# A change to a kernel

A Trainium2 kernel in Tile. Each change is traced through the code before it is run; then its result is given, and at the end why.

## The inputs

The reference program's inputs, by name, type and shape:

~~~text
x: float32 [625, 512]
src: int32 [20625]
dst: int32 [20625]
edge_type_4: int32 [20625]
edge_weight: float32 [20625]
L0_gnn_W_self: float32 [512, 512]
L0_gnn_b_self: float32 [512]
L0_gnn_W_rel: float32 [4, 512, 512]
L0_gnn_b_rel: float32 [4, 512]
L0_gnn_ln1_g: float32 [512]
L0_gnn_ln1_b: float32 [512]
L0_gnn_ln2_g: float32 [512]
L0_gnn_ln2_b: float32 [512]
L0_gnn_W_ffn1: float32 [512, 1024]
L0_gnn_b_ffn1: float32 [1024]
L0_gnn_W_ffn2: float32 [1024, 512]
L0_gnn_b_ffn2: float32 [512]
~~~

## The kernel

This version passes the check below.

~~~python
from contextlib import ExitStack
import math
import concourse.bass as bass
import concourse.tile as tile
from concourse import mybir
from concourse.masks import make_identity
from concourse._compat import with_exitstack
F32 = mybir.dt.float32
F32R = mybir.dt.float32r
I32 = mybir.dt.int32
BF16 = mybir.dt.bfloat16
AF = mybir.ActivationFunctionType
ALU = mybir.AluOpType
P = 128
def group_tiles(n_nodes, n_free, nodes):
    q = nodes / n_nodes
    return math.ceil((nodes + n_free * q + 5.0 * math.sqrt(n_free * q * (1.0 - q)) + 1.0) / P)
@with_exitstack
def gnn_layer(ctx, tc, x, edges, w_self, w_rel, w_ffn1, w_ffn2, rows_in, bf1_in, out, n_edges):
    nc = tc.nc
    N, D = out.shape
    R = w_rel.shape[0] // 32
    F = w_ffn1.shape[1]
    NT = -(-n_edges // P)
    NB = -(-N // P)
    NP = NB * P
    OFF = NP - N
    KD = D // P
    KF = F // P
    EPS = 1e-5
    GN = 30
    NG = -(-N // GN)
    KS = 32
    KJ = D // KS
    tiles = [group_tiles(N, n_edges - N, min(GN, N - g * GN)) for g in range(NG)]
    GT = tiles[0]
    t0 = [sum(tiles[:g]) for g in range(NG + 1)]
    T = t0[-1]
    FAR = 4096.0
    ENGINES = {mybir.EngineType.PE, mybir.EngineType.DVE, mybir.EngineType.Activation,
               mybir.EngineType.SP, mybir.EngineType.Pool}
    const = ctx.enter_context(tc.tile_pool(name="const", bufs=1))
    work = ctx.enter_context(tc.tile_pool(name="work", bufs=2))
    edge = ctx.enter_context(tc.tile_pool(name="edge", bufs=3))
    dram = ctx.enter_context(tc.tile_pool(name="dram", bufs=1, space=bass.MemoryType.DRAM))
    ps = ctx.enter_context(tc.tile_pool(name="ps", bufs=4, space=bass.MemoryType.PSUM))
    ps_acc = ctx.enter_context(tc.tile_pool(name="ps_acc", bufs=2, space=bass.MemoryType.PSUM))
    ps_agg = ctx.enter_context(tc.tile_pool(name="ps_agg", bufs=1, space=bass.MemoryType.PSUM))
    ps_one = ctx.enter_context(tc.tile_pool(name="ps_one", bufs=1, space=bass.MemoryType.PSUM))
    early_stack = ctx.enter_context(ExitStack())
    early = early_stack.enter_context(tc.tile_pool(name="early", bufs=1))
    xs = const.tile([P, NB, D], F32, name="xs")
    ed = const.tile([P, NT, 4], I32, name="ed")
    eg = const.tile([P, NG * GT, 4], I32, name="eg")
    wr_sb = const.tile([P, KJ, D], F32, name="wr_sb")
    brel = const.tile([R + 1, D], F32, name="brel")
    rows = const.tile([P, 5 * D], F32, name="rows")
    ws_sb = early.tile([P, KD, D], F32, name="ws_sb")
    bf1 = const.tile([P, KF], F32, name="bf1")
    w1_sb = const.tile([P, KD, F], F32, name="w1_sb")
    def load_x(b0, b1):
        nc.sync.dma_start(xs[:, b0:b1, :], x[b0 * P:b1 * P, :].rearrange("(b p) d -> p b d", p=P))
    def load_group(g, e0):
        nc.sync.dma_start(
            eg[:, t0[g]:t0[g + 1], :].rearrange("p t c -> p (t c)"),
            edges[bass.ds(e0, tiles[g] * P), :].rearrange("(p t) c -> p (t c)", p=P))
    load_x(0, 1)
    load_x(1, 3)
    load_x(3, NB)
    nc.sync.dma_start(ed, edges[0:NT * P, :].rearrange("(p t) c -> p t c", p=P))
    load_group(0, 0)
    nc.sync.dma_start(ws_sb, w_self.rearrange("(k p) n -> p k n", p=P))
    nc.sync.dma_start(brel, rows_in[:, 0:(R + 1) * D].rearrange("o (r d) -> (o r) d", r=R + 1))
    nc.sync.dma_start(bf1, bf1_in)
    g1_bc, b1_bc, g2_bc, b2_bc, bf2_bc = (rows[:, i * D:(i + 1) * D] for i in range(5))
    ident = const.tile([P, P], F32, name="ident")
    make_identity(nc, ident)
    ones = const.tile([P, 1], F32, name="ones")
    nc.vector.memset(ones, 1.0)
    half = const.tile([P, 1], F32, name="half")
    nc.vector.memset(half, -0.5)
    rs_col = const.tile([P, 1], F32, name="rs_col")
    nc.vector.memset(rs_col, -8192.0)
    key_row = const.tile([P, P], F32, name="key_row")
    nc.gpsimd.iota(key_row, pattern=[[1, P]], base=0, channel_multiplier=0,
                   allow_small_or_imprecise_dtypes=True)
    base_row = const.tile([P, NG * GT], F32, name="base_row")
    nc.gpsimd.iota(base_row, pattern=[[GN, NG], [0, GT]], base=0, channel_multiplier=0,
                   allow_small_or_imprecise_dtypes=True)
    def variance(in_, name):
        st = work.tile([P, 6], F32, tag="bn", name=f"st_{name}")
        nc.vector.bn_stats(st, in_)
        mv = work.tile([P, 2], F32, tag="mv", name=f"mv_{name}", bufs=6)
        nc.vector.bn_aggr(mv, st)
        t = work.tile([P, 3], F32, tag="rs", name=f"rs_{name}", bufs=6)
        nc.vector.tensor_scalar(t[:, 0:1], mv[:, 1:2], EPS, None, op0=ALU.add)
        return mv[:, 0:1], t
    RS = -8192.0
    def rsqrt_scaled(t):
        v, y, a = (t[:, j:j + 1] for j in range(3))
        def newton(three):
            nc.vector.scalar_tensor_tensor(a, y, v, y, op0=ALU.mult, op1=ALU.mult)
            nc.vector.scalar_tensor_tensor(y, a, three, y, op0=ALU.subtract, op1=ALU.mult)
        def first():
            nc.vector.tensor_scalar(y.bitcast(I32), v.bitcast(I32), 1, None, op0=ALU.logical_shift_right)
            nc.vector.tensor_scalar(y.bitcast(I32), y.bitcast(I32), -1.0, float(0x5F3759DF),
                                    op0=ALU.mult, op1=ALU.add)
            newton(3.0)
        def second():
            newton(12.0)
            newton(768.0)
        return first, second
    def rsqrt_pow(t, scale):
        v, y = t[:, 0:1], t[:, 1:2]
        nc.gpsimd.tensor_tensor(y, v, half, op=ALU.pow)
        if scale:
            nc.gpsimd.tensor_tensor(y, y, rs_col, op=ALU.mult)
        return y
    def norm_steps(name, in_, g_bc, add, out_, pool_pow):
        box = {}
        def stats():
            box["mean"], box["t"] = variance(in_(), name)
            if pool_pow:
                rsqrt_pow(box["t"], True)
            else:
                box["halves"] = rsqrt_scaled(box["t"])
        def scaled():
            box["a"] = work.tile([P, D], F32, tag="hn", name=f"a_{name}")
            nc.vector.scalar_tensor_tensor(box["a"], in_(), box["mean"], g_bc, op0=ALU.subtract, op1=ALU.mult)
        def end():
            nc.vector.scalar_tensor_tensor(out_(), box["a"], box["t"][:, 1:2], add, op0=ALU.mult, op1=ALU.add)
        if pool_pow:
            return [stats, scaled, end]
        return [stats, lambda: box["halves"][0](), lambda: box["halves"][1](), scaled, end]
    def transposed(dest, in_, name):
        p = ps.tile([P, KD, P], F32, tag="ps", name=f"tp_{name}")
        for k in range(KD):
            nc.tensor.transpose(p[:, k, :], in_[:, k * P:(k + 1) * P], ident)
        nc.scalar.copy(dest, p)
    def store_block(to, i, rows_):
        if i > 0:
            nc.sync.dma_start(to[i * P - OFF:(i + 1) * P - OFF, :], rows_)
            return
        whole = (P - OFF) // 16 * 16
        nc.sync.dma_start(to[0:whole, :], rows_[OFF:OFF + whole])
        nc.sync.dma_start(to[whole:P - OFF, :], rows_[OFF + whole:])
    z = const.tile([P, NB, D], F32, name="z")
    hT = early.tile([P, KD, NP], F32, name="hT")
    h_dram = dram.tile([N, D], F32, name="h_dram")
    z_kept = dram.tile([NP, D], F32, name="z_kept")
    def pre_norm(i, mean, t):
        rstd = rsqrt_pow(t, False)
        nb_ = work.tile([P, 1], F32, tag="nb", name=f"nb_{i}", bufs=4)
        nc.vector.tensor_scalar(nb_, mean, rstd, -1.0, op0=ALU.mult, op1=ALU.mult)
        nc.scalar.activation(z[:, i, :], xs[:, i, :], AF.Relu, bias=nb_, scale=rstd)
        store_block(h_dram, i, z[:, i, :])
    def self_part(i):
        p = ps.tile([P, D], F32, tag="ps", name=f"pz_{i}")
        for k in range(KD):
            nc.tensor.matmul(p, hT[:, k, i * P:(i + 1) * P], ws_sb[:, k, :],
                             start=(k == 0), stop=(k == KD - 1))
        nc.vector.tensor_add(z[:, i, :], p, z[:, i, :])
    begin = const.tile([1, NG], I32, name="begin")
    def count_below():
        dst = early.tile([P, NT], F32, name="dst")
        nc.vector.tensor_copy(dst, ed[:, :, 1])
        lt = early.tile([P, NG, NT], BF16, name="lt")
        limits = base_row.rearrange("p (g t) -> p g t", t=GT)[:, :, 0:1]
        nc.vector.tensor_tensor(lt, dst.unsqueeze(1).to_broadcast([P, NG, NT]),
                                limits.to_broadcast([P, NG, NT]), op=ALU.is_lt)
        cnt = early.tile([P, NG], F32, name="cnt")
        nc.vector.reduce_sum(cnt, lt, axis=mybir.AxisListType.X)
        return cnt
    def begins(cnt):
        p = ps.tile([P, D], F32, tag="ps", name="pbegin")
        nc.tensor.matmul(p[0:1, :NG], ones, cnt, start=True, stop=True)
        nc.vector.tensor_copy(begin, p[0:1, :NG])
    def load_groups():
        for g in range(1, NG):
            load_group(g, nc.sync.value_load(begin[0:1, g:g + 1], min_val=0, max_val=n_edges))
    def later_loads():
        for j in range(KJ):
            yield lambda j=j: (wr_sb[:, j, :], w_rel[:, j * D:(j + 1) * D])
        for i in range(5):
            n0 = (R + 1 + i) * D
            yield lambda i=i, n0=n0: (rows[:, i * D:(i + 1) * D],
                                      bass.AP(tensor=rows_in.tensor, offset=rows_in.offset + n0, ap=[[0, P], [1, D]]))
        for k in range(KD):
            for n in range(0, F, D):
                yield lambda k=k, n=n: (w1_sb[:, k, n:n + D], w_ffn1[k * P:(k + 1) * P, n:n + D])
        for f in range(KF):
            yield lambda f=f: (w2_sb[:, f, :], w_ffn2[f * P:(f + 1) * P, :])
    fl = const.tile([P, 2, NG * GT], F32, name="fl")
    key = const.tile([P, NG * GT], F32, name="key")
    bad = const.tile([P, NG * GT], F32, name="bad")
    wgt = eg[:, :, 3].bitcast(F32)
    def edge_columns(ga, gb):
        s = slice(t0[ga], t0[gb])
        d0, typ = fl[:, 0, s], fl[:, 1, s]
        nc.vector.tensor_copy(fl[:, :, s], eg[:, s, 1:3].rearrange("p t c -> p c t"))
        nc.vector.tensor_sub(d0, d0, base_row[:, s])
        nc.vector.tensor_scalar(bad[:, s], d0, 0.0, None, op0=ALU.is_lt)
        nc.vector.scalar_tensor_tensor(bad[:, s], d0, GN - 0.5, bad[:, s], op0=ALU.is_gt, op1=ALU.add)
        nc.vector.scalar_tensor_tensor(key[:, s], typ, float(KS), d0, op0=ALU.mult, op1=ALU.add)
        nc.vector.scalar_tensor_tensor(key[:, s], bad[:, s], FAR, key[:, s], op0=ALU.mult, op1=ALU.add)
    n_out = const.tile([1, 1], I32, name="n_out")
    def count_outside():
        cnt = const.tile([P, 1], F32, name="n_bad")
        nc.vector.reduce_sum(cnt, bad[:, :T], axis=mybir.AxisListType.X)
        p = ps.tile([P, D], F32, tag="ps", name="pcnt")
        nc.tensor.matmul(p[0:1, 0:1], ones, cnt, start=True, stop=True)
        nc.vector.tensor_scalar(n_out, p[0:1, 0:1], -float(T * P - n_edges), None, op0=ALU.add)
    Q = R + 2
    rdeg = const.tile([P, NB], F32, name="rdeg")
    wsT = const.tile([R + 1, NP], F32, name="wsT")
    NS = (NG + 1) * GN
    sums_dram = dram.tile([Q, NS], F32, name="sums_dram")
    def weight_hots(ga, gb):
        a, b = t0[ga], t0[gb]
        n = b - a
        d0, typ, w = fl[:, 0, a:b], fl[:, 1, a:b], wgt[:, a:b]
        oc = early.tile([P, n, GN], BF16, tag="oc", name=f"oc_{ga}")
        nc.vector.tensor_tensor(oc, d0.unsqueeze(2).to_broadcast([P, n, GN]),
                                key_row[:, :GN].unsqueeze(1).to_broadcast([P, n, GN]), op=ALU.is_equal)
        w3 = early.tile([P, n, 3], BF16, tag="w3", name=f"w3_{ga}")
        rest = early.tile([P, n], F32, tag="rest", name=f"rest_{ga}")
        nc.vector.tensor_copy(w3[:, :, 0], w)
        nc.vector.tensor_sub(rest, w, w3[:, :, 0])
        nc.vector.tensor_copy(w3[:, :, 1], rest)
        nc.vector.tensor_sub(w3[:, :, 2], rest, w3[:, :, 1])
        th = early.tile([P, n, R], BF16, tag="th", name=f"th_{ga}")
        nc.vector.tensor_tensor(th, typ.unsqueeze(2).to_broadcast([P, n, R]),
                                key_row[:, :R].unsqueeze(1).to_broadcast([P, n, R]), op=ALU.is_equal)
        wt = early.tile([P, n, 3, R], BF16, tag="wt", name=f"wt_{ga}")
        nc.vector.tensor_tensor(wt, w3.unsqueeze(3).to_broadcast([P, n, 3, R]),
                                th.unsqueeze(2).to_broadcast([P, n, 3, R]), op=ALU.mult)
        return ga, gb, oc, wt
    def weight_sums(pw, ga, gb, oc, wt):
        for g in range(ga, gb):
            for t in range(t0[g], t0[g + 1]):
                nc.tensor.matmul(pw[:GN, g * 3 * R:(g + 1) * 3 * R], oc[:, t - t0[ga], :],
                                 wt[:, t - t0[ga]].rearrange("p q r -> p (q r)"),
                                 start=(t == t0[g]), stop=(t == t0[g + 1] - 1))
    def weight_end(pw):
        w3 = early.tile([GN, NG, 3, R], F32, name="w3_all")
        nc.vector.tensor_copy(w3, pw[:GN, :NG * 3 * R].rearrange("c (g q r) -> c g q r", q=3, r=R))
        dg = early.tile([GN, Q, NG + 1], F32, name="dg")
        nc.vector.memset(dg, 0.0)
        ws, deg = dg[:, 0:R, 1:], dg[:, R, 1:]
        nc.vector.tensor_add(w3[:, :, 1, :], w3[:, :, 1, :], w3[:, :, 2, :])
        nc.vector.tensor_add(ws, w3[:, :, 0, :].rearrange("c g r -> c r g"),
                             w3[:, :, 1, :].rearrange("c g r -> c r g"))
        nc.vector.reduce_sum(deg, ws.rearrange("c r g -> c g r"), axis=mybir.AxisListType.X)
        nc.vector.tensor_scalar(dg[:, R, :], dg[:, R, :], 1.0, None, op0=ALU.max)
        nc.vector.reciprocal(dg[:, R + 1, :], dg[:, R, :])
        nc.sync.dma_start(sums_dram.rearrange("q (g c) -> c q g", c=GN), dg)
        nc.sync.dma_start(wsT, sums_dram[0:R + 1, GN - OFF:GN - OFF + NP])
        nc.sync.dma_start(rdeg, sums_dram[R + 1, GN - OFF:GN - OFF + NP].rearrange("(b p) -> p b", p=P))
    def bias_part(b, wsT_b):
        p = ps.tile([P, D], F32, tag="ps", name=f"pb_{b}")
        nc.tensor.matmul(p, wsT_b, brel, start=True, stop=True)
        nc.vector.scalar_tensor_tensor(z[:, b, :], p, rdeg[:, b:b + 1], z[:, b, :], op0=ALU.mult, op1=ALU.add)
    def first_norm(b, agg, box, pool_pow=False):
        zi = z[:, b, :]
        def total():
            nc.vector.scalar_tensor_tensor(zi, agg[b], rdeg[:, b:b + 1], zi, op0=ALU.mult, op1=ALU.add)
        def x1():
            box["x1"] = work.tile([P, D], F32, tag="x1", name=f"x1_{b}")
            return box["x1"]
        return ([total] + norm_steps(f"z{b}", lambda: zi, g1_bc, b1_bc, x1, pool_pow)
                + [lambda: nc.vector.tensor_add(zi, box["x1"], bf2_bc)])
    def feed_forward(i, x1T, w2_sb, late, pool_pow=False):
        gT = late.tile([P, KF, P], F32, tag="gT", name=f"gT_{i}")
        po, box = [], {}
        def up(f):
            pu = ps.tile([P, D], F32, tag="ps", name=f"pu_{i}_{f}")
            for k in range(KD):
                nc.tensor.matmul(pu[:, :P], w1_sb[:, k, f * P:(f + 1) * P], x1T[:, k, :],
                                 start=(k == 0), stop=(k == KD - 1))
            nc.scalar.activation(gT[:, f, :], pu[:, :P], AF.Gelu, bias=bf1[:, f:f + 1])
        def down(f):
            if f == 0:
                po.append(ps.tile([P, D], F32, tag="ps", name=f"po_{i}"))
            for f_ in (f, f + 1):
                nc.tensor.matmul(po[0], gT[:, f_, :], w2_sb[:, f_, :],
                                 start=(f_ == 0), stop=(f_ == KF - 1))
        def second_sums():
            box["y"] = late.tile([P, D], F32, tag="y", name=f"y_{i}", bufs=2)
            nc.vector.tensor_add(box["y"], po[0], z[:, i, :])
        def o():
            box["o"] = late.tile([P, D], F32, tag="o", name=f"o_{i}", bufs=2)
            return box["o"]
        norm = norm_steps(f"y{i}", lambda: box["y"], g2_bc, xs[:, i, :], o, pool_pow)
        return ([lambda f=f: up(f) for f in range(KF)] + [lambda f=f: down(f) for f in range(0, KF, 2)]
                + [second_sums] + norm + [lambda: store_block(out, i, box["o"])])
    yT, acc, ohs, agg = {}, {}, {}, {}
    G = (GT + 1) // 2
    MS = 12
    AHEAD = 3
    DIRECT = 36
    def group_of(n):
        return (n - OFF) // GN
    def yT_of(b):
        if b not in yT:
            yT[b] = edge.tile([P, KJ, P], F32, tag="yT", name=f"yT_{b}", bufs=2)
            if b == 0:
                nc.gpsimd.memset(yT[b][:, :, :OFF], 0.0)
        return yT[b]
    ready = {}
    def edge_products(g, t):
        at = t - t0[g]
        ms = edge.tile([P, D], F32, tag="ms", name=f"ms_{t}", bufs=MS)
        nc.gpsimd.indirect_dma_start(out=ms, out_offset=None, in_=h_dram[:, :],
                                     in_offset=bass.IndirectOffsetOnAxis(ap=eg[:, t, 0:1], axis=0))
        if at % G == 0:
            n = min(G, tiles[g] - at)
            ohs[g] = edge.tile([P, G, P], F32R, tag="oh", name=f"oh_{t}", bufs=4)
            nc.vector.tensor_tensor(ohs[g][:, :n, :], key[:, t:t + n].unsqueeze(2).to_broadcast([P, n, P]),
                                    key_row.unsqueeze(1).to_broadcast([P, n, P]), op=ALU.is_equal)
        w = wgt[:, t:t + 1]
        whole = t < DIRECT and t % 2 == 1
        hi = edge.tile([P, D], F32 if whole else F32R, tag="hi", name=f"hi_{t}", bufs=AHEAD + 1)
        nc.scalar.activation(hi, ms, AF.Copy, scale=w)
        parts = [hi]
        if not whole:
            lo = edge.tile([P, D], F32R, tag="lo", name=f"lo_{t}", bufs=AHEAD + 1)
            nc.vector.scalar_tensor_tensor(lo, ms, w, hi.bitcast(F32), op0=ALU.mult, op1=ALU.subtract)
            parts.append(lo)
        ready[t] = whole, ohs[g][:, at % G, :], parts
    def edge_sums(g, t):
        at = t - t0[g]
        whole, oh, parts = ready.pop(t)
        if at == 0:
            acc[g] = ps_acc.tile([P, D], F32, tag="acc", name=f"acc{g}")
        for part in parts:
            nc.tensor.matmul(acc[g], oh.bitcast(F32) if whole else oh, part,
                             start=(at == 0 and part is parts[0]),
                             stop=(at == tiles[g] - 1 and part is parts[-1]))
        return at == tiles[g] - 1
    def turn(g):
        p = acc[g].rearrange("p (j c) -> p j c", c=KS)
        n0 = OFF + g * GN
        n1 = min(n0 + GN, NP)
        b0 = n0 // P
        if n0 + KS <= (b0 + 1) * P:
            nc.vector.transpose(yT_of(b0)[:, :, n0 - b0 * P:n0 - b0 * P + KS], p)
            return
        y = edge.tile([P, KJ, KS], F32, tag="turned", name=f"turned_{g}", bufs=1)
        nc.vector.transpose(y, p)
        for b in range(b0, (n1 - 1) // P + 1):
            a0, a1 = max(n0, b * P), min(n1, (b + 1) * P)
            nc.scalar.copy(yT_of(b)[:, :, a0 - b * P:a1 - b * P], y[:, :, a0 - n0:a1 - n0])
    def through_w(b, i):
        if i == 0:
            agg[b] = ps_agg.tile([P, D], F32, tag="agg", name=f"agg{b}")
        for j in (2 * i, 2 * i + 1):
            nc.tensor.matmul(agg[b], yT[b][:, j, :], wr_sb[:, j, :], start=(j == 0), stop=(j == KJ - 1))
    late = w2_sb = None
    pw = ps_one.tile([P, D], F32, tag="one", name="pw")
    def begin_late():
        nonlocal late, w2_sb
        early_stack.close()
        late = ctx.enter_context(tc.tile_pool(name="late", bufs=1))
        w2_sb = late.tile([P, KF, D], F32, name="w2_sb")
    with tc.manual_schedule(engines=ENGINES):
        stats = variance(xs[:, 0, :], "x0")
        for i in range(NB):
            pre_norm(i, *stats)
            if i + 1 < NB:
                stats = variance(xs[:, i + 1, :], f"x{i + 1}")
            if i > 0:
                transposed(hT[:, :, (i - 1) * P:i * P], z[:, i - 1, :], f"h{i - 1}")
        transposed(hT[:, :, (NB - 1) * P:], z[:, NB - 1, :], f"h{NB - 1}")
        edge_columns(0, 1)
        cnt = count_below()
    FIRST, PACE = 22.5, 1.3
    now = 13.0
    waiting = []
    entered = 0
    def at(ready, rank, cost, step):
        nonlocal entered
        waiting.append((ready, rank, entered, cost, step))
        entered += 1
    def run_until(t):
        nonlocal now
        while waiting:
            ripe = [v for v in waiting if v[0] <= now]
            if now >= t and t < 1e8:
                return
            if not ripe:
                now = min(t, min(v[0] for v in waiting))
                if now >= t:
                    return
                continue
            v = min(ripe, key=lambda v: v[1:3])
            waiting.remove(v)
            now += v[3]
            v[4]()
    def chain(ready, rank, steps):
        (cost, after, step), rest = steps[0], steps[1:]
        def go():
            step()
            if rest:
                chain(now + after, rank, rest)
        at(ready, rank, cost, go)
    def block_steps(b):
        box = {}
        last = b == NB - 1
        def turn_x1():
            x1T = late.tile([P, KD, P], F32, tag="x1T", name=f"x1T_{b}", bufs=2)
            transposed(x1T, box["x1"], f"x1_{b}")
            nc.vector.tensor_add(xs[:, b, :], xs[:, b, :], b2_bc)
            box["ff"] = feed_forward(b, x1T, w2_sb, late, pool_pow=last)
        norm = first_norm(b, agg, box, pool_pow=last)
        ups = [(0.9, 0.0 if s < KF - 1 else 0.7, lambda s=s: box["ff"][s]()) for s in range(KF)]
        downs = [(1.72, 0.0 if s < KF // 2 - 1 else 0.3, lambda s=s: box["ff"][KF + s]()) for s in range(KF // 2)]
        return ([(1.72, 0.0 if i < KJ // 2 - 1 else 0.4, lambda i=i: through_w(b, i)) for i in range(KJ // 2)]
                + [(0.0, 0.0 if last else PACE, step) for step in norm[:-1]]
                + [(0.0, 6.0 if last else 1.0, norm[-1]), (0.7, 1.2, turn_x1)]
                + ups + downs
                + [(0.0, 0.0 if last else PACE, lambda s=s: box["ff"][s]())
                   for s in range(KF + KF // 2, KF + KF // 2 + (5 if last else 7))])
    with tc.manual_schedule(engines=ENGINES):
        groups = [0, 5, 10, 15, NG]
        hots = []
        def weights_done():
            weight_end(pw)
            begin_late()
            for i in range(NB):
                nc.sync.dma_start(z_kept[i * P:(i + 1) * P, :], z[:, i, :])
        def norms_ready():
            count_outside()
            for g_bc in (g1_bc, g2_bc):
                nc.vector.tensor_scalar(g_bc, g_bc, 1.0 / RS, None, op0=ALU.mult)
        beside = {5: [lambda: edge_columns(1, 2)], 14: [lambda: edge_columns(2, 4)],
                  23: [lambda: edge_columns(4, 8)], 28: [lambda: edge_columns(8, 14)],
                  33: [lambda: edge_columns(14, NG)], 43: [norms_ready]}
        for i in range(4):
            beside.setdefault((25, 31, 36, 41)[i], []).append(
                lambda i=i: hots.append(weight_hots(groups[i], groups[i + 1])))
        sums = {26 + 5 * i: i for i in range(4)}
        for i in range(2):
            self_part(i)
        begins(cnt)
        load_groups()
        now = FIRST
        chain(now, 3, [(3.45, 0.0, lambda i=i: self_part(i)) for i in range(2, NB)])
        loads = list(later_loads())
        group_at = [g for g in range(NG) for _ in range(tiles[g])]
        made = 0
        for t in range(T):
            g = group_at[t]
            while made < min(T, t + AHEAD + 1):
                for step in beside.get(made, ()):
                    step()
                edge_products(group_at[made], made)
                if loads and len(loads) * 1.7 > 63 - made:
                    nc.scalar.dma_start(*loads.pop(0)())
                made += 1
            run_until(FIRST + PACE * t)
            complete = edge_sums(g, t)
            now = max(now, FIRST + PACE * t) + (0.9 if t < DIRECT and t % 2 else 0.46)
            if t in sums:
                i = sums[t]
                at(now, 0, 0.04 * (t0[groups[i + 1]] - t0[groups[i]]), lambda: weight_sums(pw, *hots.pop(0)))
                if i == 3:
                    at(now + 0.1, 0, 0.0, weights_done)
                    for b in range(NB):
                        at(now + 9.0, 0, 0.86, lambda b=b: bias_part(b, wsT[:, b * P:(b + 1) * P]))
            if complete:
                turn(g)
                for b in range(NB):
                    if group_of((b + 1) * P - 1) == g:
                        chain(now + 1.8, 1, block_steps(b))
        run_until(1e9)
    some_out = nc.values_load(n_out[0:1, 0:1], min_val=0, max_val=2 * P * NT)
    with tc.If(some_out > 0):
        for b in range(NB):
            ext = [edge.tile([P, D], F32, tag="ms", name=f"ext_{b}_{i}", bufs=MS) for i in range(P // KS)]
            ext_w = const.tile([P, R + 1], F32, name=f"ext_w{b}")
            for ext_ in ext:
                nc.vector.memset(ext_, 0.0)
            nc.vector.memset(ext_w, 0.0)
            nc.sync.dma_start(z[:, b, :], z_kept[b * P:(b + 1) * P, :])
            with tc.For_i(0, NT, 1) as e:
                gi = const.tile([P, 4], I32, tag="gi", name=f"gi{b}")
                nc.vector.tensor_copy(gi, ed[:, bass.ds(e, 1), :].rearrange("p t c -> p (t c)"))
                gf = const.tile([P, 2], F32, tag="gf", name=f"gf{b}")
                nc.vector.tensor_copy(gf, gi[:, 1:3])
                nc.vector.tensor_scalar(gf[:, 0:1], gf[:, 0:1], float(OFF - b * P), None, op0=ALU.add)
                gm = work.tile([P, D], F32, tag="hn", name=f"gm{b}")
                nc.gpsimd.indirect_dma_start(
                    out=gm, out_offset=None, in_=h_dram[:, :],
                    in_offset=bass.IndirectOffsetOnAxis(ap=gi[:, 0:1], axis=0))
                for r in range(R):
                    gw = const.tile([P, 1], F32, tag="gw", name=f"gw{b}_{r}")
                    nc.vector.tensor_scalar(gw, gf[:, 1:2], float(r), gi[:, 3:4].bitcast(F32),
                                            op0=ALU.is_equal, op1=ALU.mult)
                    go = const.tile([P, P], F32, tag="go", name=f"go{b}_{r}")
                    nc.vector.tensor_scalar(go, key_row, gf[:, 0:1], gw, op0=ALU.is_equal, op1=ALU.mult)
                    pn = ps.tile([P, D], F32, tag="ps", name=f"pn{b}_{r}")
                    nc.tensor.matmul(pn[:, 0:1], go, ones, start=True, stop=True)
                    nc.vector.tensor_add(ext_w[:, r:r + 1], ext_w[:, r:r + 1], pn[:, 0:1])
                for i in range(P // KS):
                    gk = const.tile([P, 3], F32, tag="gk", name=f"gk{b}_{i}")
                    d, far, k = gk[:, 0:1], gk[:, 1:2], gk[:, 2:3]
                    nc.vector.tensor_scalar(d, gf[:, 0:1], -float(i * KS), None, op0=ALU.add)
                    nc.vector.tensor_scalar(far, d, 0.0, None, op0=ALU.is_lt)
                    nc.vector.scalar_tensor_tensor(far, d, KS - 0.5, far, op0=ALU.is_gt, op1=ALU.add)
                    nc.vector.scalar_tensor_tensor(k, gf[:, 1:2], float(KS), d, op0=ALU.mult, op1=ALU.add)
                    nc.vector.scalar_tensor_tensor(k, far, FAR, k, op0=ALU.mult, op1=ALU.add)
                    go = const.tile([P, P], F32, tag="go", name=f"gs{b}_{i}")
                    nc.vector.tensor_scalar(go, key_row, k, gi[:, 3:4].bitcast(F32), op0=ALU.is_equal, op1=ALU.mult)
                    pg = ps_one.tile([P, D], F32, tag="one", name=f"pg{b}_{i}")
                    nc.tensor.matmul(pg, go, gm, start=True, stop=True)
                    nc.vector.tensor_add(ext[i], ext[i], pg)
            deg = ext_w[:, R:R + 1]
            nc.vector.reduce_sum(deg, ext_w[:, 0:R], axis=mybir.AxisListType.X)
            nc.vector.tensor_scalar(deg, deg, 1.0, None, op0=ALU.max)
            nc.vector.reciprocal(rdeg[:, b:b + 1], deg)
            pt = ps.tile([P, D], F32, tag="ps", name=f"pt{b}")
            nc.tensor.transpose(pt[:R + 1, :P], ext_w, ident)
            nc.vector.tensor_copy(wsT[:, b * P:(b + 1) * P], pt[:R + 1, :P])
            bias_part(b, wsT[:, b * P:(b + 1) * P])
            yT[b] = edge.tile([P, KJ, P], F32, tag="yT", name=f"yT_{b}_again", bufs=2)
            for i in range(P // KS):
                nc.vector.transpose(yT[b][:, :, i * KS:(i + 1) * KS], ext[i].rearrange("p (j c) -> p j c", c=KS))
            for i in range(KJ // 2):
                through_w(b, i)
            box = {}
            for step in first_norm(b, agg, box):
                step()
            x1T = late.tile([P, KD, P], F32, tag="x1T", name=f"x1T_{b}_again", bufs=2)
            transposed(x1T, box["x1"], f"x1_{b}_again")
            for step in feed_forward(b, x1T, w2_sb, late):
                step()
_WS = ["L0_gnn_W_self", "L0_gnn_W_rel", "L0_gnn_W_ffn1", "L0_gnn_W_ffn2"]
_ROWS = ["L0_gnn_b_rel", "L0_gnn_b_self", "L0_gnn_ln1_g", "L0_gnn_ln1_b", "L0_gnn_ln2_g",
         "L0_gnn_ln2_b", "L0_gnn_b_ffn2"]
_OUTS = [((625, 512), "float32")]
def kernel(**inputs):
    import numpy as _np
    import concourse.bacc as _bacc
    from concourse.bass_utils import run_bass_kernel_spmd as _run
    nc = _bacc.Bacc("TRN2", target_bir_lowering=False, num_devices=1)
    a = {k: _np.ascontiguousarray(v) for k, v in inputs.items()}
    n_nodes = a["x"].shape[0]
    n_edges = a["src"].shape[0]
    edges = _np.stack([a["src"], a["dst"], a["edge_type_4"], a["edge_weight"].view(_np.int32)], axis=1)
    none = _np.array([[0, 4000, 0, 0]], _np.int32)
    edges = _np.concatenate([edges, _np.repeat(none, 16 * P, axis=0)])
    x = _np.concatenate([_np.zeros((-n_nodes % P, a["x"].shape[1]), a["x"].dtype), a["x"]])
    rows = _np.concatenate([a[k].reshape(-1) for k in _ROWS])[None]
    w = a["L0_gnn_W_rel"]
    a["L0_gnn_W_rel"] = _np.ascontiguousarray(
        w.reshape(w.shape[0], -1, 32, w.shape[2]).transpose(0, 2, 1, 3)).reshape(w.shape[0] * 32, -1)
    bf1 = _np.ascontiguousarray(a["L0_gnn_b_ffn1"].reshape(-1, P).T)
    arrays, args = {}, []
    for name, v in [("x", x), ("edges", edges), *((k, a[k]) for k in _WS), ("rows", rows), ("bf1", bf1)]:
        arrays[f"in_{name}_dram"] = v
        args.append(nc.dram_tensor(f"in_{name}_dram", v.shape, mybir.dt.from_np(v.dtype), kind="ExternalInput").ap())
    for i, (shape, dtype) in enumerate(_OUTS):
        dt = mybir.dt.from_np(_np.dtype(dtype))
        args.append(nc.dram_tensor(f"out_{i}_dram", shape, dt, kind="ExternalOutput").ap())
    with tile.TileContext(nc) as tc:
        gnn_layer(tc, *args, n_edges)
    r = _run(nc, [arrays], core_ids=[0])
    return r.results[0]["out_0_dram"]
~~~

## The check

Each version is built for the chip and then run in the instruction-level simulator with its race detector on. The run must end, and the outputs must be finite and agree with the reference within bounds. A version can fail by a data race, a semaphore race, a deadlock, NaN or inf, wrong values, a read of memory that it has not written, or a refusal by the build. The simulator fills memory that was never written with NaN and refuses most reads of bytes that still belong to an earlier tile. Tile gives a tile its slot at its first write; tiles of one tag take their slots in the order in which the code first writes them, while other ready work may be reordered; a deadlock over slots is found when the kernel is built. The race detector takes semaphore waits and drains, with what follows from them, as order. Queue order serves between TensorE's matmuls and transposes, except in the row-tile case below; on another engine it does not order a compute instruction's write after an earlier compute instruction's read, whatever the distance. It also counts as data races, when nothing orders them, two engines on one PSUM bank and 32-partition quadrant, reads included; two matmuls from different row tiles of one tiling mode into one bank and quadrant; and two Pool instructions in which different Q7 cores both read or both write the same 16 partitions, the cores being counted from each operand's start partition. A wait on an engine's compute instruction covers its earlier compute instructions. Most reads of SBUF or PSUM bytes last written under another tensor's name are refused, padding included.

## Change 1, to the kernel above

~~~diff
--- before.py
+++ after.py
@@ -373,7 +373,7 @@
         transposed(hT[:, :, (NB - 1) * P:], z[:, NB - 1, :], f"h{NB - 1}")
         edge_columns(0, 1)
         cnt = count_below()
-    FIRST, PACE = 22.5, 1.3
+    FIRST, PACE = 22.5, 1.1
     now = 13.0
     waiting = []
     entered = 0
@@ -402,7 +402,7 @@
             step()
             if rest:
                 chain(now + after, rank, rest)
-        at(ready, rank, cost, go)
+        at(ready, rank(len(rest)) if callable(rank) else rank, cost, go)
     def block_steps(b):
         box = {}
         last = b == NB - 1
@@ -471,7 +471,7 @@
                 turn(g)
                 for b in range(NB):
                     if group_of((b + 1) * P - 1) == g:
-                        chain(now + 1.8, 1, block_steps(b))
+                        chain(now + 1.8, lambda left: 1 if left > 12 + KF // 2 + KF // 4 else 2, block_steps(b))
         run_until(1e9)
     some_out = nc.values_load(n_out[0:1, 0:1], min_val=0, max_val=2 * P * NT)
     with tc.If(some_out > 0):
~~~

### Trace

1. Hunks.
   - Hunk 1: `PACE` goes from 1.3 to 1.1. This moves every `run_until(FIRST + PACE * t)`, and so the emission order on all five engines under `manual_schedule`. It also shortens the `PACE` gap after norm steps.
   - Hunk 2: `chain` accepts a callable rank, given `len(rest)`.
   - Hunk 3: block chains get rank 1 while `left > 12 + KF // 2 + KF // 4`, then rank 2. Tags affected by order include `agg` (1 slot), `yT` (2), `gT` (1), `ps` (4), `lo`/`hi` (4).
   - No shape, operand or allocation changes.

2. Sizes. `_OUTS` gives N=625, D=512, so NB=5, OFF=15, NG=21, KJ=16. The inputs give F=1024 and `n_edges`=20625. `edge_columns(2, 4)` runs at made=14, so two groups must cover 14 tiles: GT is at least 7. The load test `len(loads) * 1.7 > 63 - made` suits 37 loads, F=1024, KF=8. Blocks 0, 1 and 2 start after groups 3, 8 and 12; with GT=7 that is t=27, 62 and 90.

3. Where does the rank switch? A normal block has 8+6+1+1+8+4+7=35 steps, and the threshold is 18. `turn_x1` has 19 left (rank 1) and the first `up` has 18 (rank 2). Python binding is sound: integers are not callable, so the other chains keep their ranks.

4. Does `self_part(4)` still precede `early_stack.close()`? Tile cost is 0.46, or 0.9 for odd t<36. Self parts run at t=1 (now 22.96 to 26.41), t=9 (31.85 to 35.3) and t=17 (40.74 to 44.19). `weights_done` becomes ready at 68.68 and runs at t=45. This closes.

5. Can block 0's `total` read `rdeg` before `weight_end`? Its `through_w` steps run at t=31, 40, 45, 48, 50, then the five `bias_part` steps at t=53, 54, 56, 57, 58, then `through_w` at t=60, 62, 65. `total` comes after `weights_done`. No fault.

6. Does `turn(8)` block? It writes yT_2 at t=62 with `nc.scalar.copy`, reusing yT_0's slot. `hi` up to 65 is already on the ACT queue, and the last `through_w(0, 7)` is emitted ahead of `edge_sums` at t=65. The PE reaches it, so this just closes.

7. Next, `agg` with `bufs=1`. Block 1 entered `waiting` at t=62, ready at 92.78+1.8=94.58. `total(0)` entered at t=65, ready at 95.42+0.4=95.82. Both are rank 1, so `min(ripe, key=lambda v: v[1:3])` picks the earlier entry. At t=66 and 67 now is past the target. At t=68 (target 97.3, now 96.8) both are ripe: `through_w(1, 0)` is emitted first, before `total(0)`.

8. Does that only delay the PE? `through_w(1, 0)` first writes agg1 and must wait until `total(0)` on DVE has read agg0. now becomes 98.52, then 98.98; at t=69 (target 98.4) nothing runs; at t=70 (target 99.5) `total(0)` is emitted. Before it, DVE has `edge_products` 72 and 73. `lo` has `bufs=AHEAD + 1`, so lo_72 needs lo_68's slot, freed by `edge_sums(68)`. That matmul is on the PE queue behind `through_w(1, 0)`. The Trainium skill states that MATMULs start and complete in program order and that VectorE is strict FIFO. The cycle is: PE waits for `total(0)`, DVE waits at lo_72 for `edge_sums(68)`, and that waits behind the PE.

9. Does it depend on GT=7? Spare PE time per tile is 1.1-0.46=0.64, against 0.84 before. One block costs 8·1.72+0.7+8·0.9+4·1.72=28.5. At 35 tiles the old budget is 29.4, the new 22.4; with GT=8, 40 tiles give 25.6, and the next 32 give 20.5. Backlog grows either way.

10. The new rank makes backlog dangerous elsewhere. Block 0's ups and downs yield to block 1's `through_w` and norm. Once block 1 reaches ups, both chains are rank 2 and re-enter after each step, so they alternate. `gT` in `late` has one slot: `up(0)` of block 1 writes gT_1 on ACT while downs of block 0 still read gT_0 later on the PE. ACT stops at the Gelu; later `hi` copies queue behind it, and the PE stops at `edge_sums` after about AHEAD tiles, before the remaining downs. That is a second cycle of the same kind.

11. Space, operand legality and values are untouched; semaphores come from Tile. The slot cycle at `agg`, or at `gT` under a larger GT, is met first, at build. Residual doubt is GT, for which step 2 gives only a lower bound. Forecast: a deadlock over slots.

Verdict before the run: it deadlocks (chance of passing: 8 in 100).

### Result

The version deadlocked.

~~~text
DeadlockException: Deadlock detected!
Tile gT_2_2698 (needed by I-2992, InstActivation from kernel.py::280) is waiting for a slot of tag 'gT' of pool 'late' (bufs=1); all of that tag's slots are held by gT_1_2208.
If the tiles on a line above must be live at the same time, raise bufs= for their tag or give some of them another tag.
  line 565, in kernel: with tile.TileContext(nc) as tc:
~~~

## Trying a fix

Step 10 names this fault, one pair of blocks later: `gT_2_2698`, needed by I-2992, waits for the one `gT` slot that `gT_1_2208` holds. The repair must order older feed-forward steps first, without a gap before the downs; `through_w` before `total` shares the slip.

~~~diff
--- before.py
+++ after.py
@@ -413,7 +413,7 @@
             box["ff"] = feed_forward(b, x1T, w2_sb, late, pool_pow=last)
         norm = first_norm(b, agg, box, pool_pow=last)
-        ups = [(0.9, 0.0 if s < KF - 1 else 0.7, lambda s=s: box["ff"][s]()) for s in range(KF)]
+        ups = [(0.9, 0.0, lambda s=s: box["ff"][s]()) for s in range(KF)]
         downs = [(1.72, 0.0 if s < KF // 2 - 1 else 0.3, lambda s=s: box["ff"][KF + s]()) for s in range(KF // 2)]
-        return ([(1.72, 0.0 if i < KJ // 2 - 1 else 0.4, lambda i=i: through_w(b, i)) for i in range(KJ // 2)]
+        return ([(1.72, 0.0, lambda i=i: through_w(b, i)) for i in range(KJ // 2)]
                 + [(0.0, 0.0 if last else PACE, step) for step in norm[:-1]]
                 + [(0.0, 6.0 if last else 1.0, norm[-1]), (0.7, 1.2, turn_x1)]
@@ -472,5 +472,6 @@
                 for b in range(NB):
                     if group_of((b + 1) * P - 1) == g:
-                        chain(now + 1.8, lambda left: 1 if left > 12 + KF // 2 + KF // 4 else 2, block_steps(b))
+                        chain(now + 1.8, lambda left, b=b: b + (1 if left > 12 + KF // 2 + KF // 4 else 2.5),
+                              block_steps(b))
         run_until(1e9)
     some_out = nc.values_load(n_out[0:1, 0:1], min_val=0, max_val=2 * P * NT)
~~~

Late steps of block b get rank b + 2.5: behind block b+1's early steps, ahead of its ups and of all of block b+2. Without gaps, ripe downs and `total` follow directly, so `gT`, `agg` and `x1T` free in order. Space is unchanged. The risk is that older late work delays `through_w(2, ...)` until `turn(16)` wants its `yT` slot; the edge count decides that, and a passing run is likelier than not. Chance of passing: 73 in 100.

The patched version passed the check.

The run confirms that the patched order builds and passes; it was not run on a chip. The patch cures the fault and keeps `PACE` at 1.1 and the late rank. It gives up the 0.7 and 0.4 spacings, and block b's late steps no longer yield to block b+2. These hunks were not tested alone. `yT`, with two slots, still rests on pacing: nothing ties `turn(16)` to the end of `through_w(2, ...)`.

## Why change 1 failed

The deciding rule is in-order queues under `manual_schedule` plus a tag whose slots are all held: a tile's first write waits for the last use of the slot's holder, so that use must not be emitted where it waits behind that write. The Trainium skill's PSUM page gives the queue order: ScalarE is strict FIFO, and matmuls start and complete in program order.

Before the change only spacing protected these lines; no line put one block's downs before the next block's ups. With the shorter `PACE` and early steps ahead of late ones, block 2 reached its ups while block 1 still had uses of `gT_1` to emit.

On a chip. The build stops while the instructions are being ordered, so no program exists and nothing reaches a chip.

The trace in hindsight. Step 10 decided it: shared rank 2, alternating chains, one `gT` slot. It names the wrong pair, "`up(0)` of block 1 writes gT_1": the message has gT_2 waiting on gT_1.

Steps 7 and 8 reach the `agg` cycle using GT=7, only a lower bound from step 2. The builder reported `gT`, so that cycle is not the one met. The order they warn of was still open in the code, through the shared rank 1, and the patched version closes it.

Step 9's "Backlog grows either way" covers 7 and 8. At 9, 45 tiles give 28.8 against 28.5, while the next 36 give 23.0. By the printed inputs and `group_tiles`, GT is 9 and F is 1024.

To carry over. When a pacing constant in a hand-ordered emission schedule shrinks, compare each block's charged cost with the spare time before the next block starts, then check every tag, whatever its slot count, for a first write emitted before the last use of the tile whose slot it needs. Such a write is a fault only where that use waits behind it, directly or through other queues. Where that can occur, let the ranks and gaps fix the order rather than the pace.
